# A change to a kernel

A Trainium2 kernel in raw Bass. Each change is traced through the code before it is run; then its result is given, and at the end why.

## The inputs

From the reference program:

~~~python
kernel_name = 'mk_xattn_ffn_d4_seqx_r8_ebc1c0'
~~~

The reference program's inputs, by name, type and shape:

~~~text
x: float32 [8, 128, 128]
ctx_1024: float32 [8, 128, 128]
L0_ffn_w_gate: float32 [512, 128]
L0_ffn_w_up: float32 [512, 128]
L0_ffn_w_down: float32 [128, 512]
L1_xattn_wq_w: float32 [128, 128]
L1_xattn_wq_b: float32 [128]
L1_xattn_wk_w: float32 [128, 128]
L1_xattn_wk_b: float32 [128]
L1_xattn_wv_w: float32 [128, 128]
L1_xattn_wv_b: float32 [128]
L1_xattn_proj_w: float32 [128, 128]
L1_xattn_proj_b: float32 [128]
L1_ffn_w_router: float32 [128, 8]
L1_ffn_w1: float32 [8, 128, 512]
L1_ffn_w2: float32 [8, 512, 128]
L1_ffn_bias: float32 [1, 1, 128]
L2_xattn_Wq: float32 [128, 128]
L2_xattn_bq: float32 [128]
L2_xattn_Wk: float32 [128, 128]
L2_xattn_bk: float32 [128]
L2_xattn_Wv: float32 [128, 128]
L2_xattn_bv: float32 [128]
L2_xattn_Wo: float32 [128, 128]
L2_xattn_bo: float32 [128]
L2_ffn_Wr: float32 [128, 8]
L2_ffn_br: float32 [8]
L2_ffn_W_up: float32 [4, 128, 341]
L2_ffn_b_up: float32 [4, 341]
L2_ffn_W_down: float32 [8, 341, 128]
L2_ffn_b_down: float32 [8, 128]
L3_xattn_Wq: float32 [128, 128]
L3_xattn_bq: float32 [128]
L3_xattn_Wk: float32 [128, 128]
L3_xattn_bk: float32 [128]
L3_xattn_Wv: float32 [128, 128]
L3_xattn_bv: float32 [128]
L3_xattn_Wo: float32 [128, 128]
L3_xattn_bo: float32 [128]
L3_xattn_temperature: float32 [16, 1, 1]
L3_ffn_Wg: float32 [128, 8]
L3_ffn_W1: float32 [8, 128, 512]
L3_ffn_b1: float32 [8, 512]
L3_ffn_W2: float32 [8, 512, 128]
L3_ffn_b2: float32 [8, 128]
~~~

## The kernel

This version passes the check below. Parts that the changes do not touch are left out, as marked.

~~~python
from contextlib import ExitStack
import concourse.bass as bass
from concourse import mybir
B = 8
P = 128
D = 128
NH = 16
DK = D // NH
NG = 4
GH = NH // NG
GW = GH * DK
NPART = P // GW
VW = DK + 1
F = 512
# ... lines 15 to 32 left out
HB = B // 2
LN_EPS = 1e-5
QMIN = 1e-5
NORM_EPS = 1e-9
ROUND = 12582912.0
# ... lines 38 to 64 left out
        self.before, self.each, total = {}, {}, {}
        for _, each in PHASES:
            for what in each:
                total.setdefault(what, FREE.get(what, 0))
        for name, each in PHASES:
# ... lines 70 to 74 left out
    def of(self, phase, what, b, n=1):
        return b * self.each[phase][what] + (self.before[phase][what] + n)
# ... lines 77 to 79 left out
    def mark(self, ins):
        ins.then_inc(self.sem, 1)
        self.n += 1
        return self.n
# ... lines 84 to 90 left out
def build(nc, a, out):
    with ExitStack() as ctx:
        def sb(name, shape, dt=F32):
            return ctx.enter_context(nc.sbuf_tensor("sb_" + name, shape, dt))
        def sem(name):
            return ctx.enter_context(nc.semaphore(name))
        bank = [ctx.enter_context(nc.psum_tensor(f"bank{i}", [P, 512], F32)) for i in range(8)]
# ... lines 98 to 114 left out
        wq_rep = sb("wq_rep", [P, 3, NG, NPART, GW])
# ... lines 116 to 122 left out
        temp_row = sb("temp_row", [P, NH])
        itemp_row = sb("itemp_row", [P, NH])
# ... lines 125 to 140 left out
        qb = sb("qb", [P, 512])
# ... lines 142 to 158 left out
        shared = sb("shared", [P, 4, 512])
# ... lines 160 to 164 left out
        wstat = sb("wstat", [P, 3, 3])
# ... lines 166 to 183 left out
        wb_q = w1[:, 0:2, :].rearrange("p e f -> p (e f)").bitcast(BF16)[:, 0:3 * 512]\
# ... lines 185 to 187 left out
        wb_raw = early[:, 12 * D:12 * D + 3 * 512].rearrange("p (m i) -> p m i", m=3)
# ... lines 189 to 229 left out
        of = counts.of
        ld_x, ld_ctx, ld_w, ld_bit = sem("ld_x"), sem("ld_ctx"), sem("ld_w"), sem("ld_bit")
# ... lines 232 to 234 left out
        tr_ps = sem("tr_ps")
        ctxT_ready = sem("ctxT_ready")
        w_ready = sem("w_ready")
        v0_ready = sem("v0_ready")
        wsum_ready = sem("wsum_ready")
        wtot_ps = sem("wtot_ps")
        wb_ready = sem("wb_ready")
# ... lines 242 to 278 left out
        def batches(eng, step, lead, lag, own=None, marks=0):
# ... lines 280 to 303 left out
        def _(sp):
            sp.dma_start(ctx_tok[:, :, :], a["ctx_1024"].rearrange("b p d -> p b d")).then_inc(ld_ctx, 16)
            sp.dma_start(x_res[:, :, :], a["x"].rearrange("b p d -> p b d")).then_inc(ld_x, 16)
            for i, name in enumerate(("L0_ffn_w_gate", "L0_ffn_w_up")):
                sp.dma_start(wb_raw[:, i, :].rearrange("p (c i) -> p c i", c=NC),
                             a[name].rearrange("(c p) i -> p c i", p=P)).then_inc(ld_bit, 16)
            sp.dma_start(wb_raw[:, 2, :], a["L0_ffn_w_down"]).then_inc(ld_bit, 16)
# ... lines 311 to 313 left out
            for i, name in enumerate(mats):
                sp.dma_start(w_raw[:, i, :], a[name]).then_inc(ld_w, 16)
            temp = a["L3_xattn_temperature"].rearrange("h a b -> (h a b)")
            sp.dma_start(temp_row[:, :], temp.partition_broadcast(P)).then_inc(ld_w, 16)
            def small(dst, src):
                sp.dma_start(dst, src, allow_slow_non_contiguous=True).then_inc(ld_small, 16)
# ... lines 320 to 347 left out
            def place_keys(i):
                for half in range(2):
                    sp.wait_ge(k_split, B * (i - 1) + HB * (half + 1))
                    sp.wait_ge(s["s_ps"], of(KEY_PHASES[i - 1], "s_ps", B - 1, NG))
                    for part in range(NPART):
                        for j in range(GH):
                            lo = GW * part + DK * j
                            sp.dma_start(
                                k_st[lo:lo + DK, j, :, HB * half:HB * (half + 1), :]
                                .rearrange("p g b k -> p g (b k)").bitcast(F32),
                                k_part[lo:lo + DK, :, HALF * half:HALF * (half + 1)].bitcast(F32)).then_inc(k_placed, 16)
            sp.wait_ge(ctxT_ready, 2)
            sp.wait_ge(w_ready, 4)
            sp.wait_ge(wb_ready, 1)
# ... lines 362 to 386 left out
        def _(pool):
# ... lines 388 to 404 left out
            pool.memset(v_aug[:, :, :, DK:VW], 1.0).then_inc(v_ones, 1)
            def split_keys(i, b, p):
                part = k_part[:, :, bass.ds(b * P, P)]
# ... lines 408 to 412 left out
                pool.tensor_tensor(part[rows], k_raw[rows, p, :, :], part[rows], ALU.subtract).then_inc(k_lower, 1)
                pool.wait_ge(k_lower, b + (B * (i - 1) + 1))
                rows = slice(3 * GW, 4 * GW)
                pool.tensor_tensor(part[rows], k_raw[rows, p, :, :], part[rows], ALU.subtract).then_inc(k_split, 1)
# ... lines 417 to 433 left out
            def split(ph, b, p):
# ... lines 435 to 440 left out
                pool.tensor_tensor(q_st[P // 2:P, p, :], qb[P // 2:P, :], q_st[P // 2:P, p, :],
                                   ALU.subtract).then_inc(s["qst"], 1)
# ... lines 443 to 448 left out
            def experts_and_attention(mo, at):
                def add_expert(b, p, e):
                    hold(pool, s["ym"], of(mo, "ym", b, e + 1))
                    hold(pool, s["xm"], of(mo, "xm", b, e + 1))
                    pool.tensor_tensor(xb_of(b), xb_of(b), ys[:, e % 2, :], ALU.add).then_inc(s["xm"], 1)
                def shift(b, g):
# ... lines 455 to 457 left out
                    pool.tensor_tensor(p_sb[:, g, :, :], ss[:, g % 2, :, :],
                                       v8[:, g % 2, :, 0, 0:1].to_broadcast([P, GH, P]), ALU.subtract).then_inc(s["sd"], 1)
                    pool.tensor_tensor(sel[:, g % 2, :, :], sel[:, g % 2, :, :],
                                       v8[:, g % 2, :, 0, 0:1].to_broadcast([P, GH, P]), ALU.subtract).then_inc(s["sd"], 1)
                def select(b, g):
                    pool.wait_ge(s["ex"], of(at, "ex", b, 2 * g + 2))
                    pool.tensor_tensor(p_sb[:, g, :, :], p_sb[:, g, :, :], sel[:, g % 2, :, :],
                                       ALU.subtract).then_inc(s["psel"], 1)
                def step(b, p, has):
                    for g in range(NG):
# ... lines 468 to 482 left out
                        if g == 0 and has(2):
                            hold(pool, s["m_xn"], of(mo, "m_xn", b + 2))
                            pool.tensor_tensor(xb_of(b + 2), xb_of(b + 2), bias_row[:, :], ALU.add).then_inc(s["xm"], 1)
# ... lines 486 to 493 left out
            def attention(ph, next_keys=False, scaled=False):
# ... lines 495 to 516 left out
                if layer is None:
                    rows = slice(3 * GW, 4 * GW)
                    for b in range(B):
                        part = k_part[rows, :, P * b:P * (b + 1)]
                        pool.wait_ge(k0_upper, b + 1)
                        pool.tensor_tensor(part, k_raw[rows, b % 2, :, :], part, ALU.subtract).then_inc(k0_lower, 1)
                batches(pool, step, LAG, LAG)
            attention("attn0")
# ... lines 525 to 527 left out
            for i, (b0, b1) in enumerate(((0, B - 1), (B - 1, B))):
                pool.wait_ge(var_all, i + 1)
                pool.tensor_tensor(rstd_all[:, b0:b1], ve_all[:, b0:b1], minus_half[:, :].to_broadcast([P, b1 - b0]),
# ... lines 531 to 537 left out
                for u in range(U):
                    scale_of("moe3", it * U + u, u % 2)
        @block.tensor
        def _(pe):
            for what, n in FREE.items():
                pe.sem_inc(s[what], n)
            for p in range(2):
                pe.sem_inc(h_moved[p], 1)
            pe.wait_ge(const_ready, 1)
            pe.wait_ge(ld_ctx, 16)
            for half in range(2):
# ... lines 549 to 556 stand in the diff
            def project_keys(i, b, to, used=None):
                if used is not None:
                    pe.wait_ge(k_evac, used)
                for g in range(NG):
                    w = id_rep[:, g, :, :] if i == 0 else wk_rep[:, i - 1, g, :, :]
                    ins = pe.matmul(to[:, P * g:P * (g + 1)], w.rearrange("p a f -> p (a f)"),
                                    ctxT[:, bass.ds(b * P, P)], start=True, stop=True)
                ins.then_inc(k_ps, 1)
            def project_values(i, banks):
                for half in range(2):
                    for j in range(HB):
                        b = HB * half + j
# ... lines 569 to 571 left out
            def turn_input(ph, b, p, next_keys=False):
# ... lines 573 to 575 left out
                pe.wait_ge(s["qb"], of(ph, "qb", b, 0))
                pe.transpose(A_BANK[:, 0:P], xn[:, p, :], ident[:, :]).then_inc(s["xnT_ps"], 1)
            def project_queries(ph, b, p):
                pe.wait_ge(s["xnT"], of(ph, "xnT", b))
                for g in range(NG):
                    layer = LAYER.get(ph)
                    w = id_rep[:, g, :, :] if layer is None else wq_rep[:, layer, g, :, :]
# ... lines 583 to 594 left out
            def begin_attention(ph, part):
                if part == 0:
# ... lines 597 to 599 left out
                if part == 1:
                    project_queries(ph, 0, 0)
                if part == 2:
                    turn_input(ph, 1, 1)
                if part == 3:
# ... lines 605 to 626 left out
            def attention(ph, next_keys=False, begun=False):
                layer = LAYER.get(ph)
                def turn_weights(b, g):
                    pe.wait_ge(s["p"], of(ph, "p", b, g + 1))
                    pe.wait_ge(s["pt"], of(ph, "pt", b, g + 1 - 2))
                    for j in range(GH):
# ... lines 633 to 657 left out
                def step(b, p, has):
                    for g in range(NG):
# ... lines 660 to 668 left out
                        if g == 3 and next_keys and has(0):
                            if has(2):
                                pe.wait_ge(s["qb"], of(ph, "qb", b + 2))
# ... lines 672 to 674 left out
                        if ph == "attn0" and isinstance(b, int):
                            if (b, g) == (B, 2):
                                pe.wait_ge(s["qb"], of(ph, "qb", B - 1))
# ... lines 678 to 710 left out
            def experts_and_attention(mo, at):
# ... lines 712 to 732 left out
                def step(b, p, has):
                    if isinstance(b, int) and b == -1:
                        project_values(2, (bank[4], bank[1]))
                    for g in range(NG):
                        if g == 3 and has(3):
                            pe.wait_ge(s["lmax"], of(mo, "lmax", b + 3))
                            if has(1):
                                pe.wait_ge(s["qb"], of(at, "qb", b + 1))
# ... lines 741 to 817 left out
            def bitffn(ph):
# ... lines 819 to 843 left out
                pe.wait_ge(s["x"], of("attn0", "x", B - 1))
# ... lines 845 to 880 left out
            def choose_tokens(ph):
                def turn(b0, b1):
                    for b in range(b0, b1):
                        pe.wait_ge(s["xn"], of(ph, "xn", b))
                        ins = pe.transpose(PT_BANK[b // HB][:, P * (b % HB):P * (b % HB + 1)], xn8[:, b, :], ident[:, :])
                    if b1 % HB == 0:
                        ins.then_inc(xn8T_ps, 1)
                def logits(half):
                    pe.wait_ge(xn8T_ready, half + 1)
                    for b in range(HB * half, HB * (half + 1)):
                        ins = pe.matmul(bank[0][:, E * b:E * (b + 1)], xnT_all[:, b, :], wr[:, 1, :], start=True, stop=True)
                    return ins
                turn(0, HB)
                turn(HB, B - 1)
# ... lines 895 to 899 left out
                for b in range(B):
                    ins = pe.transpose(bank[1 + b // HB][0:E, P * (b % HB):P * (b % HB + 1)], prob[:, b, :], ident[:, :])
# ... lines 902 to 904 left out
                with pe.Fori(0, B // 2) as it:
                    for p in range(2):
                        b = it * 2 + p
                        for g in range(NEG):
                            pe.wait_ge(s["hT"], of("ec2", "hT", b, g + 1 - 2))
                            for c, n in enumerate(FROWS2):
                                ins = pe.matmul(bank[g % 2][0:n, P * c:P * (c + 1)], wu2[:, g, FC2 * c:FC2 * c + n],
# ... lines 912 to 914 left out
                        project_keys(3, b, bank[6 + p], b + (B * 3 - 1))
# ... lines 916 to 919 left out
                for b in range(B):
                    ins = pe.transpose(bank[3][:, E * b:E * (b + 1)], takenT[:, P * b:P * (b + 1)], ident[0:E, 0:E])
# ... lines 922 to 930 left out
                    for g in range(NEG):
                        pe.wait_ge(s["acc"], of(ph, "acc", b, g + 1 - 2))
                        for c, n in enumerate(FROWS2):
                            ins = pe.matmul(Y_BANK[g % 2][:, 0:EGRP * D], h_of(b, c)[0:n, g, :],
                                            wd2[0:n, c, EGRP * g:EGRP * (g + 1), :],
                                            start=(c == 0), stop=(c == NC2 - 1))
                        ins.then_inc(s["y_ps"], 1)
                        if b == B - 1:
                            begin_attention("attn3", g)
            pe.wait_ge(const_ready, 2)
# ... lines 941 to 955 stand in the diff
                for c in range(NC):
                    ins = pe.transpose(halfword(bank[m])[:, P * c:P * (c + 1)], wb_q[:, m, P * c:P * (c + 1)], ident_b[:, :])
            ins.then_inc(wbT_ps, 1)
            pe.wait_ge(wbT_ready, 1)
            pe.wait_ge(k_evac, 2 * NG)
            attention("attn0")
            bitffn("bit0")
            attention("attn1", next_keys=True)
            experts_and_attention("moe1", "attn2")
            choose_tokens("ecr2")
# ... lines 966 to 969 left out
        def _(act):
            own = Chain(act, act_own)
            act.wait_ge(tr_ps, 1)
            act.copy(ctxT[:, 0:HALF], bank[0][:, :]).then_inc(ctxT_ready, 1)
            act.wait_ge(tr_ps, 2)
            act.copy(ctxT[:, HALF:T], bank[1][:, :]).then_inc(ctxT_ready, 1)
            def place_keys(i, b, j0=0, j1=GH):
                if j0 == 0:
                    hold(act, k_split, b + (B * (i - 1) + 1))
                for j in range(j0, j1):
                    ins = act.activation(k_st[:, j, :, bass.ds(b, 1), :].rearrange("p g b k -> p (g b) k"),
                                         k_part[:, :, bass.ds(b * P, P)], ACT.Copy, scale=head_mask[:, j:j + 1])
                if j1 == GH:
                    ins.then_inc(k_masked, 1)
            def evacuate_keys(i, b, p, bk):
                hold(act, k_ps, b + (B * i + 1))
                if isinstance(b, int) and b < 2 and i < 2:
                    if i == 1:
                        act.wait_ge(k0_split, B)
                        act.wait_ge(k0_lower, B)
                else:
                    if i == 0:
                        act.wait_ge(k0_lower, b - 1)
                    hold(act, *((k0_split, b - 1) if i == 0 else (k_split, b + (B * (i - 1) - 1))))
                if i == 0:
                    act.copy(k_raw[:, p, :, :].rearrange("p g k -> p (g k)"), bk[:, :]).then_inc(k_evac, 1)
                else:
                    for g in range(NG):
                        ins = act.activation(k_raw[:, p, g, :], bk[:, P * g:P * (g + 1)], ACT.Identity,
                                             bias=bk_rep[:, i - 1, g:g + 1])
                    ins.then_inc(k_evac, 1)
            def copy_input(ph, b, p):
                act.wait_ge(s["xnT_ps"], of(ph, "xnT_ps", b))
                act.copy(xnT[:, p, :], A_BANK[:, 0:P]).then_inc(s["xnT"], 1)
            def copy_queries(ph, b, p):
# ... lines 1005 to 1007 left out
                if layer is None:
                    act.copy(qb[:, :], A_BANK[:, :]).then_inc(s["qb"], 1)
                else:
                    for g in range(NG):
                        ins = act.activation(qb[:, P * g:P * (g + 1)], A_BANK[:, P * g:P * (g + 1)], ACT.Identity,
                                             bias=bq_rep[:, layer, g:g + 1])
                    ins.then_inc(s["qb"], 1)
# ... lines 1015 to 1018 left out
            def moe_copy_input(ph, b, p):
                act.wait_ge(s["xnT_ps"], of(ph, "xnT_ps", b))
                act.copy(xnT[:, p, :], A_BANK[:, 0:P]).then_inc(s["xnT"], 1)
            def moe_exponents(ph, b, p):
                act.wait_ge(s["lmax"], of(ph, "lmax", b))
                act.activation(el[:, p, :], lrow[:, p, 0:E], ACT.Exp, bias=nlm[:, p, :],
                               accum_out=esum[:, p, :]).then_inc(s["lexp"], 1)
            def bit_front(ph, b, p, between=lambda: None):
                act.wait_ge(s["xnT_ps"], of(ph, "xnT_ps", b))
                act.copy(xqT[:, p, :], bit_input(p)).then_inc(s["xnT"], 1)
                between()
                act.wait_ge(s["gu_ps"], of(ph, "gu_ps", b))
                act.activation(gate[:, p, :], S_BANK[2 * p][:, :], ACT.Silu, scale=deq[:, p, 0:1]).then_inc(s["gate"], 1)
            def attention(ph, next_keys=False, begun=False):
                layer = LAYER.get(ph)
                def weights(b, g):
                    act.wait_ge(s["sx"], of(ph, "sx", b, g + 1))
                    flat = p_sb[:, g, :, :].rearrange("p j k -> p (j k)")
                    act.activation(flat, flat, ACT.Exp, scale=C).then_inc(s["p"], 1)
                def copy_weights(b, g):
                    act.wait_ge(s["pt_ps"], of(ph, "pt_ps", b, g + 1))
                    hold(act, s["pv"], of(ph, "pv", b, g + 1 - 2))
                    act.copy(pt_sb[:, g % 2, :, :].rearrange("p j k -> p (j k)"), PT_BANK[g % 2][:, :]).then_inc(s["pt"], 1)
                def copy_products(b):
                    act.wait_ge(s["pv"], of(ph, "pv", b, NG))
                    hold(act, s["oq_ps"], of(ph, "oq_ps", b, 0))
                    act.copy(oT_sb[:, :, :].rearrange("p g q -> p (g q)"), O_BANK[:, :]).then_inc(s["oT"], 1)
                def step(b, p, has):
                    for g in range(NG):
# ... lines 1048 to 1059 left out
                        if g == 1 and has(-2) and layer is not None:
                            act.wait_ge(s["onT_ps"], of(ph, "onT_ps", b - 2))
                            act.copy(onT[:, p, :], R_BANK[:, 0:P]).then_inc(s["onT"], 1)
# ... lines 1063 to 1078 left out
            def experts_and_attention(mo, at):
# ... lines 1080 to 1085 left out
                def copy_scores(b, g):
# ... lines 1087 to 1089 left out
                    act.copy(ss[:, g % 2, :, :].rearrange("p j k -> p (j k)"), S_BANK[0][:, :]).then_inc(s["ss"], 1)
                def weigh(b, p, e):
# ... lines 1092 to 1095 left out
                    act.activation(ys[:, e % 2, :], Y_BANK[1][:, 0:D], ACT.Copy, scale=gates[:, p, e:e + 1]).then_inc(s["ym"], 1)
                def step(b, p, has):
                    for g in range(NG):
                        if g == 3 and has(3):
                            hold(act, s["cnt_ps"], of(mo, "cnt_ps", b + 3))
                            act.copy(cnt_sb[:, :], A_BANK[:, 64:64 + E]).then_inc(s["cnt"], 1)
                            hold(act, s["lmax"], of(mo, "lmax", b + 3))
                            act.activation(el[:, 1 - p, :], lrow[:, 1 - p, 0:E], ACT.Exp, bias=nlm[:, 1 - p, :],
                                           accum_out=esum[:, 1 - p, :]).then_inc(s["lexp"], 1)
                        b1, g1, k1 = slot(b, g, 1)
                        if has(k1):
                            flat = p_sb[:, g1, :, :].rearrange("p j k -> p (j k)")
                            act.wait_ge(s["sd"], of(at, "sd", b1, 2 * g1 + 1))
                            act.activation(flat, flat, ACT.Exp, scale=C).then_inc(s["ex"], 1)
                            flat = sel[:, g1 % 2, :, :].rearrange("p j k -> p (j k)")
                            act.wait_ge(s["sd"], of(at, "sd", b1, 2 * g1 + 2))
                            act.activation(flat, flat, ACT.Exp, scale=C).then_inc(s["ex"], 1)
# ... lines 1113 to 1118 left out
                        if g == 1 and has(3):
                            act.wait_ge(s["m_xnT_ps"], of(mo, "m_xnT_ps", b + 3))
                            act.copy(m_xnT[:, 1 - p, :], A_BANK[:, 0:P]).then_inc(s["m_xnT"], 1)
                        if g == 2 and has(1):
                            act.wait_ge(s["xnT_ps"], of(at, "xnT_ps", b + 1))
                            act.copy(xnT[:, 1 - p, :], A_BANK[:, 0:P]).then_inc(s["xnT"], 1)
                        if g == 3 and has(-1):
                            act.wait_ge(s["onT_ps"], of(at, "onT_ps", b - 1))
                            act.copy(onT[:, 1 - p, :], W2_BANK[:, 0:P]).then_inc(s["onT"], 1)
# ... lines 1128 to 1130 left out
                        if g == 1 and has(3):
                            hold(act, s["lg_ps"], of(mo, "lg_ps", b + 3))
                            act.copy(lrow[:, 1 - p, 0:E], A_BANK[:, 0:E]).then_inc(s["lg"], 1)
                        if g == 2 and has(1):
# ... lines 1135 to 1139 left out
                            ins.then_inc(s["qb"], 1)
# ... lines 1141 to 1144 left out
                        if has(k1):
                            act.wait_ge(s["pt_ps"], of(at, "pt_ps", b1, g1 + 1))
                            hold(act, s["pv"], of(at, "pv", b1, g1 + 1 - 2))
                            act.copy(pt_sb[:, g1 % 2, :, :].rearrange("p j k -> p (j k)"), PT_BANK[0][:, :])\
                               .then_inc(s["pt"], 1)
                        if g == 1 and has(-1):
                            act.wait_ge(s["pv"], of(at, "pv", b - 1, NG))
                            hold(act, s["oq_ps"], of(at, "oq_ps", b - 1, 0))
                            act.copy(oT_sb[:, :, :].rearrange("p g q -> p (g q)"), O_BANK[:, :]).then_inc(s["oT"], 1)
                batches(act, step, LEAD, 1)
            def bitffn(ph):
                def step(b, p, has):
# ... lines 1157 to 1163 left out
                    if has(0):
                        act.wait_ge(s["hqT_ps"], of(ph, "hqT_ps", b))
                        act.copy(hqT[:, p, :], halfword(PT_BANK[p])).then_inc(s["hqT"], 1)
                        evacuate_keys(1, b, p, A_BANK)
                    place(2, GH)
                batches(act, step, 2, 2)
            def moe(ph):
                def copy_gates(b, p):
                    act.wait_ge(s["gT_ps"], of(ph, "gT_ps", b))
                    act.copy(gT[:, p, :], A_BANK[0:E, 0:P]).then_inc(s["gT"], 1)
# ... lines 1174 to 1190 left out
            def choose_tokens(ph):
                for half in range(2):
                    act.wait_ge(xn8T_ps, half + 1)
                    act.copy(xnT_all[:, HB * half:HB * (half + 1), :].rearrange("p b t -> p (b t)"),
# ... lines 1195 to 1198 left out
                for half in range(2):
                    ins = act.copy(probT[:, HALF * half:HALF * (half + 1)], bank[1 + half][0:E, :])
                ins.then_inc(probT_ready, 1)
                with act.Fori(0, B // 2) as it:
                    for p in range(2):
                        b = it * 2 + p
                        hold(act, h_moved[p], it * (16 * NC2) + 1)
                        for g in range(NEG):
                            hold(act, s["h_ps"], of("ec2", "h_ps", b, g + 1))
                            for c, n in enumerate(FROWS2):
                                ins = act.activation(h_stage[p][0:n, NEG * c + g, :], bank[g % 2][0:n, P * c:P * (c + 1)],
                                                     ACT.Silu, bias=bu2[0:n, g, c:c + 1])
                            ins.then_inc(s["hT"], 1)
                        evacuate_keys(3, b, p, bank[6 + p])
            def expert_choice(ph):
                act.wait_ge(gT_all_ready, 1)
                for b in range(2):
                    act.copy(gT[:, b, :], probT[:, P * b:P * (b + 1)]).then_inc(s["gT"], 1)
                with act.Fori(0, (B - 2) // 2) as it:
                    for p in range(2):
                        b = it * 2 + p
                        hold(act, s["y_ps"], of(ph, "y_ps", b, NEG))
                        act.copy(gT[:, p, :], probT[:, bass.ds(b * P + 2 * P, P)]).then_inc(s["gT"], 1)
                        place_keys(3, b)
                act.wait_ge(s["y_ps"], of(ph, "y_ps", B - 2, NEG))
# ... lines 1224 to 1232 stand in the diff
                for j in range(GH // 2, GH):
                    ins = act.activation(k_st[:, j, :, b, :], k_part[:, :, P * b:P * (b + 1)], ACT.Copy,
                                         scale=head_mask[:, j:j + 1])
                ins.then_inc(k0_scaled, 1)
            copies = []
            for layer in range(3):
                wt = bank[2 + layer][:, :].rearrange("p (m g f) -> p m g f", m=4, g=NG)
# ... lines 1240 to 1253 stand in the diff
            act.wait_ge(wbT_ps, 1)
            for m in range(3):
                ins = act.copy(wbT[:, m, :], halfword(bank[m]))
            ins.then_inc(wbT_ready, 1)
            attention("attn0", begun=True)
            act.wait_ge(ld_small, SMALL)
            bitffn("bit0")
            attention("attn1", next_keys=True)
            experts_and_attention("moe1", "attn2")
            choose_tokens("ecr2")
# ... lines 1264 to 1267 left out
        def _(dve):
            own = Chain(dve, dve_own)
            def need(n):
                dve.wait_ge(dve_own, own.value(n))
            def need_alone(n):
                hold(dve, dve_own, own.value(n))
            def moments(ph, b, p, x_ready=None):
# ... lines 1275 to 1280 left out
                dve.tensor_scalar(ve[:, p, :], mv[:, p, 1:2], LN_EPS, None, ALU.add).then_inc(s["var"], 1)
            def scaled(ph, b, p):
                dve.wait_ge(s["rstd"], of(ph, "rstd", b))
                return dve.tensor_scalar(xn[:, p, :], xb_of(b), mv[:, p, 0:1], rstd[:, p, :], ALU.subtract, ALU.mult)
# ... lines 1285 to 1287 left out
            def values(i, banks=PT_BANK):
                for half in range(2):
                    dve.wait_ge(v_ps, 2 * (i - 1) + half + 1)
                    bias = bv_row[:, i - 1, :].rearrange("p (o h d) -> p o h d", o=1, h=NH)
                    for j in range(HB):
                        ins = dve.tensor_tensor(v_aug[:, HB * half + j, :, 0:DK],
                                                banks[half][:, P * j:P * (j + 1)].rearrange("p (h d) -> p h d", h=NH),
                                                bias[:, 0, :, :], ALU.add)
                    ins.then_inc(v_ready, 1)
            def normalize(ph, b, p, bank_w):
                dve.wait_ge(s["oq_ps"], of(ph, "oq_ps", b))
                o = bank_w[:, :].rearrange("p (h v) -> p h v", h=NH)
                n = own.mark(dve.reciprocal(rden[:, p, :], o[:, :, DK]))
                need(n)
                dve.tensor_tensor(on[:, p, :].rearrange("p (h d) -> p h d", h=NH), o[:, :, 0:DK],
                                  rden[:, p, :].unsqueeze(2).to_broadcast([P, NH, DK]), ALU.mult).then_inc(s["on"], 1)
            def add(ph, b, p, bank_o):
                layer = LAYER.get(ph)
                if layer is None:
                    dve.wait_ge(s["on"], of(ph, "on", b))
                    dve.tensor_tensor(xb_of(b), xb_of(b), on[:, p, :], ALU.add).then_inc(s["x"], 1)
                else:
                    dve.wait_ge(s["o_ps"], of(ph, "o_ps", b))
                    n = own.mark(dve.tensor_tensor(t_row[:, p, :], bank_o[:, 0:D], bo_row[:, layer, :], ALU.add))
                    need(n)
                    dve.tensor_tensor(xb_of(b), xb_of(b), t_row[:, p, :], ALU.add).then_inc(s["x"], 1)
            def moe_maximum(ph, b, p):
# ... lines 1315 to 1319 left out
                own.mark(dve.tensor_scalar(nlm[:, p, :], top8[:, p, 0:1], -1.0, None, ALU.mult))
# ... lines 1321 to 1326 left out
            def moe_gates(ph, b, p):
                n = own.n
                dve.wait_ge(s["lexp"], of(ph, "lexp", b))
                n1 = own.mark(dve.reciprocal(rsum[:, p, :], esum[:, p, :]))
                need(n1)
                n = own.mark(dve.scalar_tensor_tensor(pr[:, p, :], el[:, p, :], rsum[:, p, :], maskf[:, p, :],
                                                      ALU.mult, ALU.mult))
# ... lines 1334 to 1340 left out
                dve.tensor_scalar(gates[:, p, :], pr[:, p, :], gsum[:, p, 2:3], None, ALU.mult).then_inc(s["gates"], 1)
# ... lines 1342 to 1355 left out
            def quantize_input(ph, b, p):
# ... lines 1357 to 1366 left out
                dve.tensor_scalar(xq[:, p, :], xr[:, p, :], ROUND, None, ALU.subtract).then_inc(s["xn"], 1)
            def attention(ph, before, marks, begun=False):
                layer = LAYER.get(ph)
                def shift(b, g):
# ... lines 1371 to 1375 left out
                    dve.tensor_tensor(p_sb[:, g, :, :], scores, mx[:, g, :].unsqueeze(2).to_broadcast([P, GH, P]),
                                      ALU.subtract).then_inc(s["sx"], 1)
# ... lines 1378 to 1415 left out
            def token_moments(before, b0, b1):
# ... lines 1417 to 1423 left out
                dve.tensor_scalar(ve_all[:, b0:b1], mv_all[:, b0:b1, 1], LN_EPS, None, ALU.add).then_inc(var_all, 1)
            def token_norms(before, b0, b1):
                dve.wait_ge(rstd_all_ready, 1 if b0 == 0 else 2)
                if b0 == 0:
                    dve.wait_ge(s["pt_ps"], of(before, "pt_ps", B - 1, B // GH))
                for b in range(b0, b1):
                    dve.tensor_scalar(xn8[:, b, :], x_res[:, b, :], mv_all[:, b, 0:1], rstd_all[:, b:b + 1],
                                      ALU.subtract, ALU.mult).then_inc(s["xn"], 1)
            def experts_and_attention(mo, at, before, marks):
                layer = LAYER[at]
                def search(b, g, between):
# ... lines 1435 to 1438 left out
                    for rnd in range(ROUNDS):
                        if b is not None:
                            src = ss if rnd == 0 else sel
# ... lines 1442 to 1457 left out
                def step(b, p, has):
                    q = 1 - p
                    def between(g, rnd):
                        if has(3):
# ... lines 1462 to 1468 left out
                            if (g, rnd) == (0, 2):
                                need(marked["m"])
                                dve.tensor_scalar(m_ve[:, :], m_mv[:, 1:2], LN_EPS, None, ALU.add).then_inc(s["m_var"], 1)
                            if (g, rnd) == (1, 0):
                                dve.wait_ge(s["m_rstd"], of(mo, "m_rstd", b + 3))
                                dve.tensor_scalar(m_xn[:, :], x3, m_mv[:, 0:1], m_rstd[:, :], ALU.subtract,
                                                  ALU.mult).then_inc(s["m_xn"], 1)
# ... lines 1476 to 1488 left out
                            if (g, rnd) == (2, 3):
# ... lines 1490 to 1493 left out
                                dve.tensor_tensor(seen[:, :], seen[:, :], maskf[:, q, :], ALU.add).then_inc(s["lmax"], 1)
# ... lines 1495 to 1501 left out
                            if (g, rnd) == (3, 3):
                                hold(dve, s["cnt"], of(mo, "cnt", b + 3))
                                need(marked["m"])
                                dve.scalar_tensor_tensor(gates[:, q, :], cnt_sb[:, :], float(CAPACITY), pr[:, q, :],
                                                         ALU.is_lt, ALU.mult).then_inc(s["gates"], 1)
                        if has(1):
# ... lines 1508 to 1513 left out
                            if (g, rnd) == (1, 2):
                                need(marked["a"])
                                dve.tensor_scalar(ve[:, q, :], mv[:, q, 1:2], LN_EPS, None, ALU.add).then_inc(s["var"], 1)
# ... lines 1517 to 1535 left out
            def bitffn(ph, before, marks):
                def step(b, p, has):
# ... lines 1538 to 1543 left out
                    if has(0):
                        dve.wait_ge(s["gate"], of(ph, "gate", b))
                        dve.scalar_tensor_tensor(h0[:, p, :], S_BANK[2 * p + 1][:, :], deq[:, p, 1:2],
                                                 gate[:, p, :], ALU.mult, ALU.mult).then_inc(s["h0"], 1)
# ... lines 1548 to 1555 left out
                    if has(-1):
                        dve.wait_ge(s["dn_ps"], of(ph, "dn_ps", b - 1))
                        dve.scalar_tensor_tensor(xb_of(b - 1), O_BANK[:, 0:D], deq[:, q, 2:3], xb_of(b - 1), ALU.mult,
                                                 ALU.add).then_inc(s["x"], 1)
                    if has(0):
# ... lines 1561 to 1567 left out
                        dve.tensor_scalar(hq[:, p, :], gate[:, p, :], ROUND, None, ALU.subtract).then_inc(s["h"], 1)
                batches(dve, step, 2, 2, own, marks)
            def moe(ph, before, marks):
                def add_bias(b):
                    dve.wait_ge(s["b2_ps"], of(ph, "b2_ps", b))
                    dve.tensor_tensor(xb_of(b), xb_of(b), O_BANK[:, 0:D], ALU.add).then_inc(s["bias"], 1)
                def add_expert(b, p, e):
# ... lines 1575 to 1579 left out
                    dve.scalar_tensor_tensor(xb_of(b), Y_BANK[e % 2][:, 0:D], gates[:, p, e:e + 1], xb_of(b),
                                             ALU.mult, ALU.add).then_inc(s["acc"], 1)
# ... lines 1582 to 1602 left out
            def choose_tokens(ph, before):
# ... lines 1604 to 1606 left out
                n = own.mark(dve.tensor_tensor(lg_all[:, :, :], bank[0][:, 0:B * E].rearrange("p (b e) -> p b e", e=E),
                                               br_row[:, :].unsqueeze(1).to_broadcast([P, B, E]), ALU.add))
# ... lines 1609 to 1611 left out
                dve.tensor_tensor(lg_all[:, :, :], lg_all[:, :, :], lmax_all[:, :].unsqueeze(2).to_broadcast([P, B, E]),
                                  ALU.subtract).then_inc(lg_all_ready, 1)
                dve.wait_ge(lexp_all, 1)
                n = own.mark(dve.tensor_reduce(lsum_all[:, :], prob[:, :, :], AX, ALU.add))
                need(n)
                n = own.mark(dve.reciprocal(rsum_all[:, :], lsum_all[:, :]))
                need(n)
                dve.tensor_tensor(prob[:, :, :], prob[:, :, :], rsum_all[:, :].unsqueeze(2).to_broadcast([P, B, E]),
                                  ALU.mult).then_inc(prob_ready, 1)
                dve.wait_ge(probT_ready, 1)
                for rnd in range(EC_K // 8):
                    src = probT if rnd == 0 else takenT
                    n = own.mark(dve.max(ec8[:, rnd % 2, :], src))
                    need(n)
                    n = own.mark(dve.match_replace(takenT, ec8[:, rnd % 2, :], src, TAKEN))
# ... lines 1627 to 1632 left out
                dve.tensor_tensor(probT, probT, takenT, ALU.mult).then_inc(gT_all_ready, 1)
                dve.wait_ge(taken_ps, 1)
                dve.tensor_tensor(gates_all[:, :, :], prob[:, :, :], bank[3][:, 0:B * E].rearrange("p (b e) -> p b e", e=E),
                                  ALU.mult).then_inc(ec_gates, 1)
            def expert_choice(ph):
                dve.wait_ge(ec_gates, 1)
                def batch(b, then):
                    dve.wait_ge(s["b2_ps"], of(ph, "b2_ps", b))
                    n = own.mark(dve.tensor_tensor(xb_of(b), xb_of(b), O_BANK[:, 0:D], ALU.add))
                    for g in range(NEG):
                        dve.wait_ge(s["y_ps"], of(ph, "y_ps", b, g + 1))
                        for e in range(EGRP):
# ... lines 1645 to 1649 left out
                            ins = dve.scalar_tensor_tensor(xb_of(b), Y_BANK[g % 2][:, D * e:D * (e + 1)], gcol, xb_of(b),
                                                           ALU.mult, ALU.add)
# ... lines 1652 to 1673 left out
            dve.tensor_copy(v_aug[:, :, :, 0:DK], ctx_tok[:, :, :].rearrange("p b (h d) -> p b h d", h=NH))\
               .then_inc(v0_ready, 1)
            dve.wait_ge(const_ready, 1)
            n = own.mark(dve.tensor_reduce(head_mask[:, :], ident[:, :].rearrange("p (a j d) -> p j a d", a=NPART, j=GH),
                                           mybir.AxisListType.XY, ALU.add))
            dve.wait_ge(ld_x, 16)
            for b in range(LAG):
                moments("attn0", b, b)
                scaled("attn0", b, b).then_inc(s["xn"], 1)
            def mask_keys(b):
                dve.wait_ge(k0_split, b + 1)
                dve.wait_ge(k0_lower, b + 1)
                for j in range(GH // 2):
# ... lines 1687 to 1692 stand in the diff
                dve.wait_ge(k_evac, b + 1)
                dve.tensor_copy(part, k_raw[:, b % 2, :, :]).then_inc(k0_upper, 1)
                dve.wait_ge(k0_upper, b + 1)
# ... lines 1696 to 1731 stand in the diff
            need(n)
            n = own.mark(dve.tensor_tensor(bq_rep[:, 2, :], bq_rep[:, 2, :], itemp_rep[:, :], ALU.mult))
            bitffn("bit0", "attn0", MARKS["bit0"])
            attention("attn1", "bit0", MARKS["attn1"], begun=True)
            experts_and_attention("moe1", "attn2", "attn1", MARKS["attn2"])
            choose_tokens("ecr2", "attn2")
            expert_choice("ec2")
            attention("attn3", "ec2", MARKS["attn3"], begun=True)
            moe("moe3", "attn3", MARKS["moe3"])
NORM, SPLIT, SHIFT, ROWS = 2, 1, NG, 1
MARKS = {
    "attn0": 2 * (NORM + SHIFT + ROWS),
    "attn1": 2 * (NORM + SHIFT + ROWS + 1),
    "attn3": 2 * (NORM + SHIFT + ROWS + 1),
    "attn2": 2 * (2 * NORM + 9 + ROWS + 1 + NG * ROUNDS * GH * 2),
# ... lines 1747 to 1765 left out
~~~

## The check

Each version is built for the chip and then run in the instruction-level simulator with its race detector on. The run must end, and the outputs must be finite and agree with the reference within bounds. A version can fail by a data race, a semaphore race, a deadlock, NaN or inf, wrong values, a read of memory that it has not written, or a refusal by the build. The simulator fills memory that was never written with NaN and refuses most reads of bytes that still belong to an earlier tile. The race detector takes semaphore waits and drains, with what follows from them, as order. Queue order serves between TensorE's matmuls and transposes, except in the row-tile case below; on another engine it does not order a compute instruction's write after an earlier compute instruction's read, whatever the distance. It also counts as data races, when nothing orders them, two engines on one PSUM bank and 32-partition quadrant, reads included; two matmuls from different row tiles of one tiling mode into one bank and quadrant; and two Pool instructions in which different Q7 cores both read or both write the same 16 partitions, the cores being counted from each operand's start partition. A wait on an engine's compute instruction covers its earlier compute instructions. Most reads of SBUF or PSUM bytes last written under another tensor's name are refused, padding included.

## Change 1, to the kernel above

~~~diff
--- before.py
+++ after.py
@@ -549,8 +549,8 @@
                 for i in range(4):
                     ins = pe.transpose(bank[half][:, P * i:P * (i + 1)], ctx_tok[:, 4 * half + i, :], ident[:, :])
                 ins.then_inc(tr_ps, 1)
-            pe.wait_ge(ld_w, 16 * 13)
-            for layer in range(3):
+            def turn_projections(layer):
+                pe.wait_ge(ld_w, 16 * 13)
                 for i in range(4):
                     ins = pe.transpose(bank[2 + layer][:, P * i:P * (i + 1)], w_raw[:, 4 * layer + i, :], ident[:, :])
                 ins.then_inc(tr_ps, 1)
@@ -941,15 +941,19 @@
             for b in range(LAG):
                 turn_input("attn0", b, b)
                 project_queries("attn0", b, b)
+                turn_projections(b)
             pe.wait_ge(ctxT_ready, 2)
-            pe.wait_ge(s["qb"], of("attn0", "qb", 1))
             for b in range(B):
-                project_keys(0, b, bank[6 + b % 2], b - 1 if b >= 2 else None)
                 if b == 1:
+                    pe.wait_ge(s["qb"], of("attn0", "qb", 1))
+                project_keys(0, b, bank[7 - b % 2], b - 1 if b >= 2 else None)
+                if b == 1:
+                    turn_projections(2)
+                if b == HB - 1:
                     pe.wait_ge(wsum_ready, 3)
                     pe.wait_ge(const_ready, 4)
                     pe.matmul(bank[5][:, 0:3], ones[:, :], wstat[:, 0, :], start=True, stop=True).then_inc(wtot_ps, 1)
-            pe.wait_ge(wb_ready, 1)
+            pe.wait_ge(wb_ready, 3)
             pe.wait_ge(ctxT_ready, 2)
             pe.wait_ge(w_ready, 4)
             for m in range(3):
@@ -1224,9 +1228,6 @@
                 place_keys(3, B - 2)
                 begin_attention("attn3")
             begin_attention("attn0")
-            act.wait_ge(ld_bit, 48)
-            for m in range(3):
-                act.activation(shared[:, m, :], wb_raw[:, m, :], ACT.Abs, accum_out=wstat[:, 0, m:m + 1]).then_inc(wsum_ready, 1)
             def scale_keys(b):
                 act.wait_ge(k0_split, b + 1)
                 act.wait_ge(k0_lower, b + 1)
@@ -1240,14 +1241,19 @@
                 copies += [(wk_rep[:, layer, :, part, :], wt[:, 1, :, :]) for part in range(NPART)]
                 copies += [(wv_T[:, layer, :], bank[2 + layer][:, 2 * D:3 * D]),
                            (wo_T[:, layer, :], bank[2 + layer][:, 3 * D:4 * D])]
-            act.wait_ge(tr_ps, 5)
-            each = -(-len(copies) // (B - 1))
+            each = -(-len(copies) // (B - 2))
+            act.wait_ge(ld_bit, 48)
             for b in range(B):
-                evacuate_keys(0, b, b % 2, bank[6 + b % 2])
+                evacuate_keys(0, b, b % 2, bank[7 - b % 2])
                 if b >= 1:
                     scale_keys(b - 1)
-                for dst, src in copies[each * b:each * (b + 1)]:
-                    ins = act.copy(dst, src)
+                if b < 3:
+                    act.activation(shared[:, b, :], wb_raw[:, b, :], ACT.Abs, accum_out=wstat[:, 0, b:b + 1])\
+                       .then_inc(wsum_ready, 1)
+                if 1 <= b < B - 1:
+                    act.wait_ge(w_ready, (b + 1) // 2)
+                    for dst, src in copies[each * (b - 1):each * b]:
+                        ins = act.copy(dst, src)
                 if b == B - 2:
                     ins.then_inc(w_ready, 1)
             scale_keys(B - 1)
@@ -1687,6 +1693,31 @@
                     ins = dve.tensor_scalar(k_st[:, j, :, b, :], k_part[:, :, P * b:P * (b + 1)], head_mask[:, j:j + 1],
                                             None, ALU.mult)
                 ins.then_inc(k0_masked, 1)
+            def scale_queries(layer):
+                dve.wait_ge(tr_ps, 3 + layer)
+                wt = bank[2 + layer][:, 0:P].rearrange("p (g f) -> p g f", g=NG)
+                for part in range(NPART):
+                    if layer == 2:
+                        scale = itemp_row[:, :].rearrange("p (g j o) -> p g j o", g=NG, o=1).to_broadcast([P, NG, GH, DK])
+                        ins = dve.tensor_tensor(wq_rep[:, layer, :, part, :].rearrange("p g (j d) -> p g j d", d=DK),
+                                                wt.rearrange("p g (j d) -> p g j d", d=DK), scale, ALU.mult)
+                    else:
+                        ins = dve.tensor_copy(wq_rep[:, layer, :, part, :], wt)
+                ins.then_inc(w_ready, 1)
+            def scale_weights():
+                dve.wait_ge(wtot_ps, 1)
+                n = own.mark(dve.tensor_scalar(wstat[:, 1, :], bank[5][:, 0:3], 1.0 / (F * D), QMIN, ALU.mult, ALU.max))
+                need(n)
+                need(own.mark(dve.reciprocal(wstat[:, 2, :], wstat[:, 1, :])))
+            def quantize_weights(m):
+                n = own.mark(dve.tensor_scalar(wb_raw[:, m, :], wb_raw[:, m, :], wstat[:, 2, m:m + 1], ROUND,
+                                               ALU.mult, ALU.add))
+                need(n)
+                n = own.mark(dve.tensor_scalar(wb_raw[:, m, :], wb_raw[:, m, :], ROUND, 1.0, ALU.subtract, ALU.min))
+                need(n)
+                dve.tensor_scalar(wb_q[:, m, :], wb_raw[:, m, :], -1.0, None, ALU.max).then_inc(wb_ready, 1)
+            dve.wait_ge(ld_w, 16 * 13)
+            need(own.mark(dve.reciprocal(itemp_row[:, :], temp_row[:, :])))
             rows = slice(GW, 2 * GW)
             for b in range(B):
                 part = k_part[:, :, P * b:P * (b + 1)]
@@ -1696,36 +1727,13 @@
                 dve.tensor_tensor(part[rows], k_raw[rows, b % 2, :, :], part[rows], ALU.subtract).then_inc(k0_split, 1)
                 if b >= 1:
                     mask_keys(b - 1)
+                if b < 3:
+                    scale_queries(b)
+                if b == HB:
+                    scale_weights()
+                if b > HB:
+                    quantize_weights(b - HB - 1)
             mask_keys(B - 1)
-            dve.wait_ge(ld_w, 16 * 13)
-            n = own.mark(dve.reciprocal(itemp_row[:, :], temp_row[:, :]))
-            need(n)
-            for layer in range(3):
-                dve.wait_ge(tr_ps, 3 + layer)
-                wt = bank[2 + layer][:, :].rearrange("p (m g f) -> p m g f", m=4, g=NG)
-                for part in range(NPART):
-                    if layer == 2:
-                        scale = itemp_row[:, :].rearrange("p (g j o) -> p g j o", g=NG, o=1).to_broadcast([P, NG, GH, DK])
-                        ins = dve.tensor_tensor(wq_rep[:, layer, :, part, :].rearrange("p g (j d) -> p g j d", d=DK),
-                                                wt[:, 0, :, :].rearrange("p g (j d) -> p g j d", d=DK), scale, ALU.mult)
-                    else:
-                        ins = dve.tensor_copy(wq_rep[:, layer, :, part, :], wt[:, 0, :, :])
-                ins.then_inc(w_ready, 1)
-            dve.wait_ge(wtot_ps, 1)
-            n = own.mark(dve.tensor_scalar(wstat[:, 1, :], bank[5][:, 0:3], 1.0 / (F * D), QMIN, ALU.mult, ALU.max))
-            need(n)
-            n = own.mark(dve.reciprocal(wstat[:, 2, :], wstat[:, 1, :]))
-            need(n)
-            for m in range(3):
-                n = own.mark(dve.tensor_scalar(wb_raw[:, m, :], wb_raw[:, m, :], wstat[:, 2, m:m + 1], ROUND,
-                                               ALU.mult, ALU.add))
-            need(n)
-            for m in range(3):
-                n = own.mark(dve.tensor_scalar(wb_raw[:, m, :], wb_raw[:, m, :], ROUND, 1.0, ALU.subtract, ALU.min))
-            need(n)
-            for m in range(3):
-                ins = dve.tensor_scalar(wb_q[:, m, :], wb_raw[:, m, :], -1.0, None, ALU.max)
-            ins.then_inc(wb_ready, 1)
             attention("attn0", None, MARKS["attn0"], begun=True)
             dve.wait_ge(ld_small, SMALL)
             n = own.mark(dve.reciprocal(itemp_rep[:, :], temp_rep[:, :]))
~~~

### Trace

Step 1. Inventory, in diff order.
- PE hunk 1: the transposes of `w_raw` into `bank[2 + layer]` become `turn_projections(layer)`, which waits `ld_w` 208 and increments `tr_ps` once.
- PE hunk 2: `turn_projections(b)` moves into the `LAG` loop and layer 2 goes after key batch 1. The `qb` wait moves to b = 1. Key banks become `bank[7 - b % 2]`. The `wstat` matmul into bank 5 moves to b = 3. The PE wait becomes `wb_ready` 3.
- ACT hunk 1: the three Abs activations leave the front.
- ACT hunk 2: `tr_ps` 5 is removed, `each` is over B - 2, and Abs runs at b = 0..2. Copies run at b = 1..6 behind `w_ready` (b + 1) // 2.
- DVE hunk 1: defines `scale_queries`, `scale_weights` and `quantize_weights`. `wb_ready` is now incremented once per matrix.
- DVE hunk 2: these run at b = 0..2, b = 4 and b = 5..7, and the old block is removed.

Step 2. `tr_ps` counts. The context transposes give 1 and 2. `moments("attn0", b, b)` indexes two-slot buffers, so `LAG` is read as 2, its definition being left out. Layers 0 and 1 then give 3 and 4, and layer 2 after key batch 1 gives 5. DVE waits `3 + layer`: 3, 4, 5. The counts agree.

Step 3. Are the ACT copies behind the right layer, and kept off a bank that DVE is reading? GW = 4 * 8 = 32 and NPART = 4, so each layer has 4 + 2 = 6 copies, 18 in all, and `each` = ceil(18/6) = 3.
- b = 1, 2 take copies 0..5, layer 0, `w_ready` 1.
- b = 3, 4 take layer 1 behind 2.
- b = 5, 6 take layer 2 behind 3.

DVE's increment for a layer sits on its last read of that bank, so the two engines never share bank 2, 3 or 4. ACT's own increment, at b = 6, follows its wait for 3, so it cannot satisfy one of those waits. `w_ready` 4 means everything is done. This closes both the bank question and the mixed-increment question.

Step 4. Do PE, ACT and DVE deadlock?
- PE's first `ld_w` wait needs only DMAs that SP issues near its start.
- DVE b = 0 needs `k_evac` 1 (ACT b = 0), then `tr_ps` 3, issued before any keys.
- ACT b = 1 needs `w_ready` 1 from DVE b = 0. PE b = 2 needs `k_evac` 1.
- ACT b = 2 needs `k_ps` 3 and `k0_split` 1, then gives the third `wsum_ready`.
- PE b = 3 has issued keys 3 and waits `wsum_ready` 3, which needs only `k_ps` 3. The matmul gives `wtot_ps` 1.
- DVE b = 4 needs `k_evac` 5, hence PE b = 4, which comes after that matmul, then `wtot_ps` 1.
- ACT b = 5 needs `w_ready` 3 from DVE b = 2.

No cycle appears on the printed lines.

Step 5. Bank 7 for key batch 0 without the `qb` wait. Is that bank still `A_BANK`, which ACT reads for the second query batch? Only one of banks 6 and 7 can be `A_BANK`. Batch 1 into bank 6 is behind `qb` and batch 0 into bank 7 is not. The definition of `A_BANK` is left out, so this is undecided. From b = 2, `k_evac` b - 1 covers the evacuation of batch b - 2 in the same bank.

Step 6. Abs writes `shared[:, b, :]` between evacuations. Whether another view of `shared` is live then is in lines left out. Its inputs `wb_raw` are covered by `ld_bit` 48, moved ahead of the loop. The `wstat[:, 0, b]` columns are all written before `wsum_ready` 3.

Step 7. DVE arithmetic. `scale_weights` waits on each result through `need`. `quantize_weights(m)` has a `need` between add, subtract/min and the final max, and the next call touches another m. Marks: the old block had 1 + 1 + 1 + 3 + 3 = 9, and the new one has 1 + 2 + 2 * 3 = 9, so the chain value entering `attention("attn0")` is unchanged. `itemp_row` is waited on before the loop, and `temp_row` is behind `ld_w` 208. The bank-5 read is behind `wtot_ps`. Operand memories are the same as before.

Step 8. Who consumes `wb_ready`? The old DVE code incremented once, after all three final max instructions: value 1 meant that every `wb_raw` row had been read and every `wb_q` row written. The new code increments at b = 5, 6 and 7, to 1, 2 and 3. PE's wait was raised to 3. The SP block has another, outside every hunk: `sp.wait_ge(ctxT_ready, 2)`, `sp.wait_ge(w_ready, 4)`, `sp.wait_ge(wb_ready, 1)`. It still asks for 1, which now means only matrix 0.

Step 9. Does another wait in that group cover matrices 1 and 2? `w_ready` 4 comes from ACT's last copy at b = 6. That needs `k_evac` work up to batch 6 and `w_ready` 3, which DVE gave at b = 2. ACT's evacuation of batch 6 holds on `k0_split` 5, that is DVE b = 4, and its `scale_keys(5)` on `k0_split` 6, DVE b = 5's split, before `quantize_weights(0)`. None of these reaches `quantize_weights(1)` at b = 6 or `quantize_weights(2)` at b = 7. `ctxT_ready` is far earlier. So SP passes with DVE still due to read and write `wb_raw[:, 1, :]` and `wb_raw[:, 2, :]` in place.

Step 10. What does SP do after those waits? Lines 362 to 386 are left out, so the destinations are unseen. The three waits match the three users of start-up memory: `ctx_tok` (read for `ctxT`), `w_raw`, and `wb_raw`, a view `early[:, 12 * D:...]`. A `wb_ready` wait on a DMA engine's issuer serves only to hold back reuse of the bytes that the quantization uses. A DMA into `early` would then be unordered with DVE's reads and writes of matrices 1 and 2. A later unseen wait on `wbT_ps` or an attention semaphore could close it; nothing printed does. The Trainium skill's DMA page says waits happen on the issuing sequencer before dispatch, so the transfer itself adds no protection.

Step 11. Remaining PE transposes: `bank[0..2]` are behind `ctxT_ready` 2 and `w_ready` 4, and `wb_q` behind `wb_ready` 3. These hold.

Step 12. Weighing. The stale `sp.wait_ge(wb_ready, 1)` is the strongest finding: the meaning of the count changed, one waiter was updated and the other was not. The expected result is an unordered DMA write over `wb_raw` while DVE still quantizes matrices 1 and 2, which the race detector would report whatever the actual timing. The bank 7 and `shared` questions are secondary and, if bad, would also be data races. The forecast is a data race, with the residual doubt in the hidden SP destinations.

Verdict before the run: it fails with a data race (chance of passing: 15 in 100).

### Result

The version passed the check.

## Why change 1 passed

A near version failed with a data race:

~~~text
PsumBankConflict: PSUM bank conflict (core 0): Activation READ(bank2) and the earlier DVE READ(bank2) both use PSUM bank 2, partitions 0-31, and nothing orders them: the earlier instruction is DVE instruction #17 and engine Activation is only synchronized with DVE instructions through #13.
Prior Instruction I-8275 : DVE TensorCopy out=[dt.float32@sb_wq_rep_set+96:[[1536, 128], [128, 4], [1, 32]]] in=[dt.float32@bank2_set:[[512, 128], [1, 128]]]  update:S[w_ready]++1
Current Instruction I-5650 : ACT TensorCopy wait:S[tr_ps]>=5 out=[dt.float32@sb_wk_rep_set:[[1536, 128], [128, 4], [1, 32]]] in=[dt.float32@bank2_set+128:[[512, 128], [1, 128]]] 
~~~

From that version to this one:

~~~diff
--- before.py
+++ after.py
@@ -1251,7 +1251,6 @@
                     act.activation(shared[:, b, :], wb_raw[:, b, :], ACT.Abs, accum_out=wstat[:, 0, b:b + 1])\
                        .then_inc(wsum_ready, 1)
-                if b == 1:
-                    act.wait_ge(tr_ps, 5)
-                if b >= 1:
+                if 1 <= b < B - 1:
+                    act.wait_ge(w_ready, (b + 1) // 2)
                     for dst, src in copies[each * (b - 1):each * b]:
                         ins = act.copy(dst, src)
~~~

The riskiest change lets ACT copy banks 2 to 4 while DVE is still copying from them in the key loop. `act.wait_ge(w_ready, (b + 1) // 2)` keeps the two apart. It gives 1, 1, 2, 2, 3, 3 for b = 1..6, matching 18 copies taken three at a time, six per layer. Each DVE increment sits on the fourth and last `wq_rep` copy of its layer.

The near version waited `tr_ps` 5 instead, which orders ACT after PE's transposes and not after DVE's reads. Its message names DVE #17, output offset 96 = 3 * 32 and `update:S[w_ready]++1`: layer 0's last part. ACT's first `wk_rep` copy, at `bank2_set+128`, was ordered only through DVE #13. The rule that two engines on one bank and quadrant conflict, reads included, comes from the stated check and the message. The Trainium skill's PSUM page reports the same for ScalarE and VectorE reads on silicon.

The kernel before the change also used `tr_ps` 5. There, DVE copied the queries after its key loop, whose last `k_evac` wait needs ACT's evacuation of batch 7, issued after all 18 copies. Moving the DVE copies forward removed that order.

On a chip. No chip run of this version is shown, and a pass in the simulator leaves that open.

The trace in hindsight. Step 10 went wrong, and step 12 ranked its guess first. Step 8 read `sp.wait_ge(wb_ready, 1)` correctly: it now covers matrix 0 only. Step 10 then assumed that a DMA behind it writes `wb_raw`, saying that the wait "serves only to hold back reuse". A weak wait is a data race only with a conflicting access it fails to order, and no printed SP line after those waits touches `wb_raw` or `wb_q`. That was visible before the run: the printed code held a question, not a pair of accesses. The pass shows that the checker found no such conflict; whether disjoint bytes or another wait explains it is not printed.

Step 4 was also loose. Before its third Abs, ACT needs `k0_split` 2 and `k0_lower` 2 through `scale_keys(1)`, not just `k0_split` 1. DVE's second split precedes `scale_queries(1)`, so no cycle follows. Step 3 was right, including the 18 copies and the waits.

To carry over. When PSUM readers on two engines are moved into an overlapping phase, check that one engine waits on the other's last read of the bank, since a wait on the producer orders neither reader against the other. When a semaphore's count changes meaning, call a stale waiter a data race only once the conflicting access behind it is identified.
